# A change to a kernel

A Trainium2 kernel in raw Bass. Each change is traced through the code before it is run; then its result is given, and at the end why.

## The inputs

The reference program's inputs, by name, type and shape:

~~~text
x: float32 [8, 512, 256]
cond_8: float32 [8, 8]
L0_cond_skill_gate: float32 [8, 256, 1024]
L0_cond_skill_up: float32 [8, 256, 1024]
L0_cond_skill_down: float32 [8, 1024, 256]
L0_cond_shared_gate: float32 [256, 1024]
L0_cond_shared_up: float32 [256, 1024]
L0_cond_shared_down: float32 [1024, 256]
L1_cond_W_base: float32 [256, 256]
L1_cond_b_base: float32 [256]
L1_cond_As: float32 [8, 16, 256]
L1_cond_Bs: float32 [8, 256, 16]
~~~

## The kernel

This version passes the check below. Parts that the changes do not touch are left out, as marked.

~~~python
from contextlib import ExitStack
import concourse.bass as bass
from concourse import mybir
ALU = mybir.AluOpType
ACT = mybir.ActivationFunctionType
AX_X = mybir.AxisListType.X
F32 = mybir.dt.float32
F32R = mybir.dt.float32r
U32 = mybir.dt.uint32
P = 128
TOP_K = 2
MOE_SCALE = 1.0 / 12
LORA_SCALE = 32.0 / 16
GATE, UP = 0, 1
S2, S3, S4, S1, A11, A22, A12 = range(7)
B11, B21, B22, T1, T2, T3, T4 = range(7)
A21, B12 = S1, T1
BLOCKS_A = [[A11, A12], [A21, A22]]
BLOCKS_B = [[B11, B12], [B21, B22]]
PRODUCTS = [(0, A11, B11, True), (2, S1, T1, True), (3, S3, T3, True), (1, S2, T2, True),
            (0, A12, B21, False), (2, S4, B22, False), (3, A22, T4, False)]
NP = len(PRODUCTS)
BANKS = [0, 2, 3, 1]
def cond_resid_kernel(nc, x, cond, skill_gate, skill_up, skill_down, shared_gate, shared_up,
                      shared_down, w_base, b_base, lora_a, lora_b, out):
    B, S, H = x.shape
    E, _, I = skill_gate.shape
    R = lora_a.shape[1]
    HC = H // P
    IC = I // P
    PAIRS = IC // 2
    PW = 2 * P
    TT = S // P
    K = TOP_K * IC
    Q = B // 2
    NU = Q * PAIRS
    assert HC == 2 and TT == 4 and E * R == P and H == 256 and S == 512 and E == 8
    assert PAIRS == 4 and Q == 4
    L1_STEP = 5
    CONST_STEP = 3
    BW_STEP = 5
# ... lines 42 to 48 stand in the diff
    SEVEN = [1, 3, 5, 6, 7]
    FIRST_SEVEN = SEVEN[1:]
    WHOLE_FIRST = len(SEVEN) - len(FIRST_SEVEN)
    NS = len(SEVEN)
    HS = S // 2
    with ExitStack() as ctx:
        def sb(name, shape, dt=F32):
            return ctx.enter_context(nc.sbuf_tensor(name, shape, dt))
        def psum(name):
            return ctx.enter_context(nc.psum_tensor(name, [P, 512], F32))
        def sem(name):
            return ctx.enter_context(nc.semaphore(name))
        wide = sb("wide", [P, PAIRS, 2 * 2 * NP * P], F32R)
        sh_dn = sb("sh_dn", [P, 2 * PAIRS * 2 * H], F32R)
        xc = [sb(f"xc{n}", [P, 2 * NP * S], F32R) for n in range(2)]
        inner_s = [sb(f"inner_{n}", [P, 4, S], F32R) for n in ("hi", "lo")]
        raw01 = sb("raw01", [P, 2, 6 * PW])
        xbuf = sb("xbuf", [P, 12 * PW])
        post = sb("post", [P, 11 * S])
        stage = sb("stage", [P, 2, HC * S])
        b_t = sb("b_t", [P, H])
        w_id = sb("w_id", [P, HC * H])
        w_eff = sb("w_eff", [P, HC * H])
        bias = sb("bias", [P, H])
        bias_t = sb("bias_t", [P, HC])
        ident = sb("ident", [P, P])
        logits = sb("logits", [P, B, E])
        top = sb("top", [P, B, 8])
        top_e = sb("top_e", [P, B, 8], U32)
# ... lines 78 to 171 left out
        def ex_left(par, n_s, hl, part, n):
# ... lines 173 to 175 left out
            return ex_gu(hl, SEVEN[n_s] % PAIRS, part, c, p)
# ... lines 177 to 263 left out
        mul_done = sem("mul_done")
# ... lines 265 to 287 left out
        ex_s_made = sem("ex_s_made")
        ex_s_hi = sem("ex_s_hi")
        ex_s_split = sem("ex_s_split")
        gu_hi = sem("gu_hi")
        ex_t1_made = sem("ex_t1_made")
        ex_t_made = sem("ex_t_made")
        ex_t_hi = sem("ex_t_hi")
        ex_t_ready = sem("ex_t_ready")
        ident_zero = sem("ident_zero")
        ident_ready = sem("ident_ready")
        s1_made = sem("s1_made")
        s_made = sem("s_made")
        t_made = sem("t_made")
        v_done = sem("v_done")
        c22_done = sem("c22_done")
        x_rows = x.rearrange("b (p t) h -> b p t h", t=TT)
        out_rows = out.rearrange("b (p t) h -> b p t h", t=TT)
        sk_gate = skill_gate.rearrange("e (c p) i -> e p c i", p=P)
        sk_up = skill_up.rearrange("e (c p) i -> e p c i", p=P)
        sk_down = skill_down.rearrange("e (j c p) h -> e j p c h", p=P, c=2)
        FIRST = [0, 2, 1, 3]
        FIRST_DONE = [[0, 4, 1, 5], [2, 6, 3, 7]]
        def nth(u, t):
            return 4 * u + (FIRST[t] if u == 0 else t) + 1
        def blocks(u, part, t):
            return (FIRST_DONE[part][t] if u == 0 else 8 * u + 4 * part + t) + 1
        def matrix_no(u, part):
            return 2 * (u - PAIRS) + part
        def products(u, part, n):
            return 8 * PAIRS + NP * matrix_no(u, part) + n + 1
        def rights(q, n):
            return 4 if q == 0 else 4 + NP * (q - 1) + n
# ... lines 320 to 329 stand in the diff
            return sum(2 * pr < k for pr in sevens_of(first)) + (0 if first else b * NS - WHOLE_FIRST)
        def whole(b, k, first):
            now = k - 2 * sum(2 * pr < k for pr in sevens_of(first))
            return now if first else b * (K - 2 * NS) + 2 * WHOLE_FIRST + now
        def seven_no(b, n_s):
            return b * NS + n_s - WHOLE_FIRST
        block = ctx.enter_context(nc.Block())
        @block.sync
        def _(sp):
            sg = shared_gate.rearrange("(c p) i -> p c i", p=P)
            su = shared_up.rearrange("(c p) i -> p c i", p=P)
            sd = shared_down.rearrange("(j c p) h -> j p c h", p=P, c=2)
            def load_gate_up(j):
                cols = slice(j * PW, (j + 1) * PW)
                sp.dma_start(raw_part(j % 2, GATE), sg[:, :, cols]).then_inc(sh_landed[j], 16)
                sp.dma_start(raw_part(j % 2, UP), su[:, :, cols]).then_inc(sh_landed[j], 16)
            def load_down(j):
                sp.dma_start(raw_dn(j % 2).rearrange("p (c h) -> p c h", c=2), sd[j]).then_inc(dn_landed[j], 16)
            def load_routed(b, s, pairs):
                e = sp.value_load(top_e[0:1, b, s:s + 1], min_val=0, max_val=E - 1)
                gate = sk_gate[bass.ds(e, 1)].rearrange("e p c i -> (e p) c i")
                up = sk_up[bass.ds(e, 1)].rearrange("e p c i -> (e p) c i")
                down = sk_down[bass.ds(e, 1)].rearrange("e j p c h -> (e j) p c h")
                for j in pairs:
                    if s > 0:
                        sp.wait_ge(weights_ready, b * (TOP_K * PAIRS) + j + 1)
                    else:
                        sp.wait_ge(weights_ready, b * (TOP_K * PAIRS) - PAIRS + j + 1)
                    fill_slot(j, gate, up, down)
# ... lines 359 to 462 left out
            sp.wait_ge(ex_t_ready, 2)
# ... lines 464 to 531 left out
        def _(pool):
# ... lines 533 to 585 left out
            for u in range(NU):
# ... lines 587 to 593 left out
                if u == NU - 2:
                    pool.wait_ge(ex_t_ready, 1)
# ... lines 596 to 620 left out
            def sums_of_weights(b, n_s, b_first=False):
                s_, j = divmod(SEVEN[n_s], PAIRS)
                st = seven_no(b, n_s)
                pool.wait_ge(raw_landed[j], b * (48 * TOP_K) + 48 * (s_ + 1))
                if not (b_first and SEVEN[n_s] == FIRST_SEVEN[0]):
                    pool.wait_ge(ex_s_split, st)
                v = gu_of(raw[j]).rearrange("p g (c i) -> p g c i", c=HC)
                a11, a12 = v[:, :, 0, P:PW], v[:, :, 1, P:PW]
                a21, a22 = v[:, :, 0, 0:P], v[:, :, 1, 0:P]
                s1, s2, s3, s4 = (s_tmp[:, :, n, :] for n in (S1, S2, S3, S4))
                G.tensor_tensor(s1, a21, a22, ALU.add).then_inc(ex_s1_made, 1)
                G.tensor_tensor(s3, a11, a21, ALU.subtract)
                pool.wait_ge(ex_s1_made, 2 * st + 1)
                G.tensor_tensor(s2, s1, a11, ALU.subtract).then_inc(ex_s1_made, 1)
                pool.wait_ge(ex_s1_made, 2 * st + 2)
                G.tensor_tensor(s4, a12, s2, ALU.subtract).then_inc(ex_s_made, 1)
            def ex_c22(b, n_s):
                st = seven_no(b, n_s)
                pool.wait_ge(ex_v_done, st + 1)
                pool.wait_ge(ex_u1_done, st + 1)
                for part in (GATE, UP):
                    half = slice(part * HS, (part + 1) * HS)
                    last = G.tensor_tensor(ex_v[:, half], ex_v[:, half], ex_u1[:, half], ALU.add)
                last.then_inc(ex_c22_done, 1)
            def row(b, first, last):
                if first:
                    add_shared(Q - 1)
                    pool.wait_ge(sh_stored, 16 * B)
                    sums_of_weights(b, 1, True)
                else:
                    sums_of_weights(b, 1)
                    ex_c22(b, 0)
# ... lines 653 to 660 stand in the diff
                ex_c22(b, 4)
            row(0, True, False)
            with pool.Fori(1, B - 1) as i:
                row(i, False, False)
            row(B - 1, False, True)
        @block.tensor
        def _(pe):
            PASSES = [(0, 0), (0, 1), (1, 0)]
            def product(dst, left_, right_, start, stop, adds=False):
                for n, (a, b) in enumerate(PASSES):
                    last = pe.matmul(dst, left_[a], right_[b], start=start and n == 0,
                                     stop=stop and n == len(PASSES) - 1, skip_group_check=adds)
                return last
            def output(j, part, t, bank):
                for c in range(HC):
                    last = product(ring[bank][:], [left(j, hl, part, BLOCKS_A[t // 2][c]) for hl in range(2)],
                                   [right(0, hl, BLOCKS_B[c][t % 2]) for hl in range(2)], c == 0, c == HC - 1)
                last.then_inc(product_done, 1)
            def first_gate(r):
                for c in range(HC):
                    if r == 0:
                        pe.wait_ge(left_hi, c + 1)
                    pe.wait_ge(right_hi, 2 * r + c + 1)
                    for i, bank in ((0, 0), (1, 2)):
                        if r > 0 and c == 0:
                            pe.wait_ge(sh_gelu, i + 1)
                        pe.matmul(ring[bank][:], left(0, 0, GATE, BLOCKS_A[i][c]), right(0, 0, BLOCKS_B[c][r]),
                                  start=c == 0, stop=False)
                    if r == 0:
# ... lines 690 to 712 left out
            def outputs(u, part):
                for t in range(4):
# ... lines 715 to 718 left out
                    elif u == 1:
# ... lines 720 to 723 left out
            def matrix(u, part):
# ... lines 725 to 727 left out
                for n, (bank, a, b, opens) in enumerate(PRODUCTS):
# ... lines 729 to 735 left out
                    elif n in (1, 2):
# ... lines 737 to 740 left out
                    elif n == 3:
# ... lines 742 to 745 left out
                    elif n in (4, 5):
# ... lines 747 to 770 left out
                    last = pe.transpose(dst[:, t * P:(t + 1) * P], src[:, t, c * P:(c + 1) * P], ident[:])
                last.then_inc(turned, 1)
            pe.wait_ge(ident_ready, 1)
            for _ in range(13):
                pe.transpose(ring[3][:, 0:P], ident[:], ident[:])
            pe.wait_ge(x_landed[0], 16)
            for c in range(HC):
                turn(acc[0][c], x_nat, c)
            for _ in range(5):
                pe.transpose(ring[3][:, 0:P], ident[:], ident[:])
            first_unit()
            for u in range(1, NU):
                if u < PAIRS:
                    outputs(u, GATE)
                    shared_down_part(u - 1, 0)
                    outputs(u, UP)
                    shared_down_part(u - 1, 1)
                else:
                    matrix(u, GATE)
                    shared_down_part(u - 1, 0)
                    matrix(u, UP)
                    shared_down_part(u - 1, 1)
            def project(par, k, dst, part):
                j, p = k % IC // 2, k % 2
                for c in range(HC):
                    last = product(dst[:], [ex_gu(hl, j, part, c, p) for hl in range(2)],
                                   [x_cur(par, hl)[:, c * S:(c + 1) * S] for hl in range(2)],
                                   c == 0, c == HC - 1)
                return last
# ... lines 800 to 807 stand in the diff
                        pe.wait_ge(gelu_done, whole(b, k - 1, first))
                    elif n == 1:
                        pe.wait_ge(mul_done, whole(b, k - 1, first))
                    elif n == 2:
                        pe.wait_ge(mul_done, whole(b, k, first))
                    elif n == 3:
                        pe.wait_ge(ex_copied, 2 * st + 1)
                    elif n in (4, 5):
                        pe.wait_ge(ex_copied, 2 * st + n - 3)
                    else:
                        pe.wait_ge(ex_v_done, st + 1)
                    for part in (GATE, UP):
                        last = product(ring[bank][:, part * HS:(part + 1) * HS],
                                       [ex_left(par, n_s, hl, part, a_) for hl in range(2)],
                                       [ex_right(par, hl, b_) for hl in range(2)],
                                       opens and part == GATE and n != 3, True, True)
                    last.then_inc(ex_product, 1)
            def down_chunk(k, first):
                return 1 - k % 2 if k // 2 in sevens_of(first) else k % 2
            def down(b, k, first):
                j, p = k % IC // 2, down_chunk(k, first)
                pe.wait_ge(inner_ready, b * K + k + 1)
                for m in range(HC):
                    last = product(ps_acc[m][:], [ex_dn(hl, j, p, m) for hl in range(2)],
                                   [v[:, k % 4, :] for v in inner_s], k == 0, k == K - 1)
                    if k == K - 1 and m < HC - 1:
                        last.then_inc(sum_done, 1)
                last.then_inc(down_done, 1)
            def fold(b):
# ... lines 837 to 849 left out
            def down_last():
                b = B - 1
                def one(m, k, hl_w, hl_x):
                    return pe.matmul(ps_acc[m][:], ex_dn(hl_w, k % IC // 2, down_chunk(k, False), m), inner_s[hl_x][:, k % 4, :],
                                     start=False, stop=k == K - 1 and (hl_w, hl_x) == (0, 1))
                for m in range(HC):
                    for k in (K - 2, K - 1):
                        pe.wait_ge(inner_hi, b * K + k + 1)
                        one(m, k, 0, 0)
                        one(m, k, 1, 0)
                        pe.wait_ge(inner_ready, b * K + k + 1)
# ... lines 861 to 897 left out
            def row(b, par, first, steps=range(K)):
                for k in steps:
# ... lines 900 to 905 left out
                    if k // 2 in sevens_of(first):
                        if k % 2 == 0:
                            seven_products(b, par, k, SEVEN.index(k // 2), first)
# ... lines 909 to 913 left out
                    behind_seven = k // 2 - 1 in sevens_of(first) or (k < 2 and not first)
                    st = seventh(b, k, first)
                    if behind_seven:
                        if k % 2 == 0:
                            pe.wait_ge(ex_mul, 3 * st - 2)
                    elif k >= 2:
                        pe.wait_ge(gelu_done, whole(b, k - 1, first))
                    elif k == 0:
# ... lines 922 to 925 left out
                    if behind_seven:
                        pe.wait_ge(ex_c_done, 2 * st - 1 + k % 2)
                    elif k >= 2:
# ... lines 929 to 937 left out
                    if k == 1 and not first:
                        down(b - 1, K - 2, False)
                        down(b - 1, K - 1, False)
                    if k == 2:
                        pe.wait_ge(acc0_out, 2 * Q)
                    if k >= 2 and k // 2 - 1 not in sevens_of(first):
                        down(b, k - 2, first)
                    elif k > 2 and k % 2 == 1:
# ... lines 946 to 958 left out
            with pe.Fori(0, (B - 2) // 2) as i:
                row(i * 2 + 1, 1, False, range(TURN_STEP, K))
                row(i * 2 + 2, 0, False)
                row(i * 2 + 3, 1, False, range(TURN_STEP))
            row(B - 1, 1, False, range(TURN_STEP, K))
# ... lines 964 to 966 left out
        def _(act):
# ... lines 968 to 974 left out
            def split_sums(j):
                act.wait_ge(s_made, j + 1)
                act.wait_ge(product_done, 8 * (j + 1))
                take_hi(lefts(j, 0, slice(0, 2), S2, S1 + 1), s_tmp).then_inc(left_hi, 1)
# ... lines 979 to 1079 left out
            split_sums(0)
            for u in range(1, NU):
# ... lines 1082 to 1129 left out
                if q == 0:
                    split_sums(u)
# ... lines 1132 to 1149 left out
            def split_sums_w(b, par, n_s, b_first):
                st = seven_no(b, n_s)
                act.wait_ge(ex_s_made, st + 1)
                if not b_first or SEVEN[n_s] > FIRST_SEVEN[1]:
                    act.wait_ge(ex_product, (st - 1) * NP)
                take_hi(sums_w(par, n_s, 0), s_tmp).then_inc(ex_s_hi, 1)
            def ex_copy_out(b, k, n_s, first):
                st = seven_no(b, n_s)
                if first and SEVEN[n_s] == FIRST_SEVEN[0]:
                    act.wait_ge(turned_w, 1)
                    act.wait_ge(a_ready, 1)
                elif SEVEN[n_s] == L1_STEP // 2 + 1:
                    act.wait_ge(o_ready, b * 2)
                for n, to, bank in ((0, ring[1][:], 0), (1, ex_v, 2)):
                    act.wait_ge(ex_product, st * NP + n + 1)
                    if n == 0:
                        if k // 2 - 1 in sevens_of(first):
                            act.wait_ge(ex_u1_done, st)
                        else:
                            act.wait_ge(gelu_done, whole(b, k, first))
                    else:
                        act.wait_ge(ex_mul, 3 * st)
                    nc.scalar.copy(to, ring[bank][:]).then_inc(ex_copied, 1)
            def ex_copy_u1(n_s, b):
                st = seven_no(b, n_s)
                act.wait_ge(ex_product, st * NP + 4)
                nc.scalar.copy(ex_u1, ring[1][:]).then_inc(ex_u1_done, 1)
            def ex_gelu_of(b, k, n_s, first):
                st = seven_no(b, n_s)
                act.wait_ge(ex_product, st * NP + 5)
                act.wait_ge(mul_done, whole(b, k, first))
                gelu_of(gelu[0][:, 0:HS], ring[0][:, 0:HS]).then_inc(ex_gelu, 1)
                act.wait_ge(ex_c_done, 2 * st + 1)
                gelu_of(gelu[0][:, HS:S], ex_c12[:, 0:HS]).then_inc(ex_gelu, 1)
                act.wait_ge(ex_c_done, 2 * st + 2)
                act.wait_ge(ex_c22_done, st + 1)
                gelu_of(gelu[1].rearrange("p (t n) -> p t n", t=2), ex_c2[:, :, 0:HS]).then_inc(ex_gelu, 1)
            def ex_inner_hi(b, k, n_s):
                st = seven_no(b, n_s)
                for i in range(2):
                    act.wait_ge(ex_mul, 3 * st + 2 + i)
# ... lines 1191 to 1197 stand in the diff
                    if pr >= 2 * PAIRS:
                        if not last:
                            split_routed(b + 1, 0, pr - 2 * PAIRS, seven, down_done, b * K + 2 * pr - 6)
                    elif pr >= PAIRS:
                        split_routed(b, 1, pr - PAIRS, seven, down_done, b * K + 2 * pr - 6)
                    elif first:
                        split_routed(b, 0, pr, seven, product_done, products(NU - PAIRS + pr, UP, NP - 1))
                    else:
                        split_routed(b, 0, pr, seven, down_done, b * K + 2 * pr - 6)
                def split_sums(n_s):
                    if n_s < NS:
                        split_sums_w(b, par, n_s, first)
                    elif not last:
                        split_sums_w(b + 1, 1 - par, n_s - NS, False)
                def fold_hi():
                    act.wait_ge(w_eff_done, b + 1)
                    take_hi(w_eff_s[0], w_eff[:]).then_inc(w_eff_hi, 1)
                for k in range(K):
                    if k // 2 in sevens_of(first):
                        if k % 2 == 0:
                            n_s = SEVEN.index(k // 2)
                            if k // 2 - 1 in sevens_of(first):
                                ex_inner_hi(b, k - 2, n_s - 1)
# ... lines 1221 to 1232 stand in the diff
                    act.wait_ge(gate_done, whole(b, k, first) + 1)
                    if k < 2 and first:
                        act.wait_ge(sh_mul, 4 * (NU - 1) + k + 1)
                    elif k // 2 - 1 in sevens_of(first) or k < 2:
                        act.wait_ge(ex_mul, 3 * seventh(b, k, first))
                    else:
                        act.wait_ge(mul_done, whole(b, k - 1, first))
# ... lines 1240 to 1247 stand in the diff
                        if not first:
                            act.wait_ge(fold_done, b)
                        nc.scalar.activation(bw_s[0], b_t[:], ACT.Identity, scale=coef_now[:, par, TOP_K:TOP_K + 1])\
                            .then_inc(bw_hi, 1)
                    act.wait_ge(mul_done, whole(b, k, first) + 1)
                    if k >= 4 or not first:
                        act.wait_ge(down_done, b * K + k - 3)
                    else:
                        act.wait_ge(sh_down_done, 2 * NU - 1 + k // 2)
                    take_hi(inner_s[0][:, k % 4, :], inner[k % 2]).then_inc(inner_hi, 1)
                    if k == 1 and not first:
# ... lines 1259 to 1264 stand in the diff
                        act.wait_ge(layer1_landed, 6 * 16)
                        act.wait_ge(product_done, products(NU - 1, UP, NP - 1))
                        act.wait_ge(rights_stored, 32 * (Q - 1))
                        take_hi(a_s[0], a_nat).then_inc(a_hi, 1)
                    if k == X_STEP and not last:
                        act.wait_ge(xf_landed, b * 16 + 16)
                        if first:
                            act.wait_ge(sums_stored, 16)
                            take_hi(x_cur(1, 0), xf).then_inc(x_hi, 1)
                        else:
                            act.wait_ge(ex_product, (b * NS - WHOLE_FIRST) * NP)
                            take_hi(x_cur(1 - par, 0)[:, HS:S], xf[:, HS:S]).then_inc(x_hi, 1)
            row(0, 0, True, False)
            with act.Fori(0, (B - 2) // 2) as i:
                row(i * 2 + 1, 1, False, False)
                row(i * 2 + 2, 0, False, False)
            row(B - 1, 1, False, True)
            for n, (c, cols) in enumerate(LAST_PARTS):
                act.wait_ge(x1_done, (B - 1) * 2 + n + 1)
                take_hi(x1_s[0][:, c, cols], x1[:, c * S:(c + 1) * S][:, cols]).then_inc(x1_hi, 1)
        @block.vector
        def _(dve):
            V = nc.vector
            def take_lo(dst, src, hi):
                return V.tensor_tensor(dst, src, hi.bitcast(F32), ALU.subtract)
            def split_left(j):
                dve.wait_ge(left_hi, LEFT_BLOCKS[j])
                take_lo(lefts(j, 1, slice(0, 2), S1, A12 + 1), raw4(j), lefts(j, 0, slice(0, 2), S1, A12 + 1))\
                    .then_inc(left_ready, 1)
            def split_sums(j):
                dve.wait_ge(left_hi, LEFT_SUMS[j])
                take_lo(lefts(j, 1, slice(0, 2), S2, S1 + 1), s_tmp, lefts(j, 0, slice(0, 2), S2, S1 + 1))\
                    .then_inc(left_ready, 1)
            def split_shared_down(j):
                dve.wait_ge(sh_dn_hi, j + 1)
                take_lo(shared_down_pair(1, j), raw_dn(j % 2), shared_down_pair(0, j)).then_inc(sh_dn_ready, 1)
            def split_right(qn, n, src, done):
                dve.wait_ge(right_hi, done)
                if qn > 0 and n in (B11, B21, B22):
                    take_lo(both(right(qn, 1, n)), src, both(right(qn, 0, n))).then_inc(right_ready, 1)
                else:
                    take_lo(right(qn, 1, n), src, right(qn, 0, n)).then_inc(right_ready, 1)
            def turn_x(qn, r):
                dve.wait_ge(x_landed[r], 16 + 128 * qn)
                if qn > 1:
                    dve.wait_ge(right_hi, rights(qn - 1, NP))
                    dve.wait_ge(right_ready, rights(qn - 1, NP))
                dve.wait_ge(xt_stored[r], 32 * qn)
                blk = x_blk1 if qn == 1 and r == 1 else x_blk
                for c in range(HC):
                    V.transpose(xt(r, c), blk[:, c, :]).then_inc(xt_in, 1)
            def split_sums_x(to, b):
                dve.wait_ge(ex_t_hi, b + 1)
                take_lo(to[1], t_tmp, to[0]).then_inc(ex_t_ready, 1)
# ... lines 1319 to 1324 stand in the diff
            def mul_block(u, t, bank):
                dve.wait_ge(sh_gelu, nth(u, t))
                dve.wait_ge(product_done, blocks(u, UP, t))
                if u > 0:
                    dve.wait_ge(sh_inner_hi, 4 * (u - 1) + t + 1)
                V.tensor_tensor(i_t[t], g_t[t], ring[bank][:], ALU.mult).then_inc(sh_mul, 1)
            def sums(u, part):
                m = matrix_no(u, part)
                dve.wait_ge(product_done, products(u, part, 2))
                dve.wait_ge(copied, 2 * m + 2)
                V.tensor_tensor(v57, ring[3][:], v57, ALU.add).then_inc(v_done, 1)
                dve.wait_ge(product_done, products(u, part, 3))
                V.tensor_tensor(u1, ring[1][:], u1, ALU.add).then_inc(u1_done, 1)
            def off_diagonals(u, part):
                m = matrix_no(u, part)
                dve.wait_ge(u1_done, m + 1)
                for n in range(2):
                    to = (g_t if part == GATE else i_t)[1 + n]
                    dve.wait_ge(product_done, products(u, part, 5 + n))
                    if part == UP:
                        dve.wait_ge(sh_inner_hi, 4 * (u - 1) + 2 + n)
                    V.tensor_tensor(to, ring[2 + n][:], u1, ALU.add).then_inc(c_done, 1)
            def shared_mul(u, t):
                dve.wait_ge(sh_gelu, 4 * u + t + 1)
                m = matrix_no(u, UP)
                if t == 0:
                    dve.wait_ge(product_done, products(u, UP, 4))
                    dve.wait_ge(sh_inner_hi, 4 * (u - 1) + 1)
                    V.tensor_tensor(i_t[0], g_t[0], ring[0][:], ALU.mult).then_inc(sh_mul, 1)
# ... lines 1354 to 1426 left out
            split_sums(0)
            for u in range(1, NU):
# ... lines 1429 to 1431 left out
                if q > 0:
                    sums(u, GATE)
# ... lines 1434 to 1451 left out
                if u == PAIRS:
                    split_sums(PAIRS - 1)
# ... lines 1454 to 1468 left out
                if q > 0:
                    sums(u, UP)
# ... lines 1471 to 1477 left out
                else:
# ... lines 1479 to 1484 left out
                    if u < PAIRS - 1:
                        split_sums(u)
# ... lines 1487 to 1504 left out
            def layer1_sum(b):
                dve.wait_ge(base_landed, b * 16 + 16)
                for m in range(HC):
                    if m < HC - 1:
                        dve.wait_ge(sum_done, b + 1)
                    else:
                        dve.wait_ge(down_done, b * K + K)
                    V.tensor_tensor(x1[:, m * S:(m + 1) * S], ps_acc[m][:], base[:, m * S:(m + 1) * S],
                                    ALU.add).then_inc(x1_done, 1)
            def layer1_lo(b):
                dve.wait_ge(x1_hi, b * 2 + 2)
                take_lo(x1_s[1], x1.rearrange("p (c s) -> p c s", c=HC), x1_s[0]).then_inc(x1_ready, 1)
            def fold_lo(b):
                dve.wait_ge(w_eff_hi, b + 1)
                take_lo(w_eff_s[1], w_eff[:], w_eff_s[0]).then_inc(w_eff_ready, 1)
            def turn_output(b):
                dve.wait_ge(out_landed, b * 128)
                dve.wait_ge(o_t_done, b * 2 + 2)
                V.transpose(stage[:, 0, :], post[:, 0:2 * S]).then_inc(o_ready, 2)
            def split_sums_w(b, par, n_s):
                dve.wait_ge(ex_s_hi, seven_no(b, n_s) + 1)
                take_lo(sums_w(par, n_s, 1), s_tmp, sums_w(par, n_s, 0)).then_inc(ex_s_split, 1)
            def ex_inner(par, s, to, g, up):
                V.scalar_tensor_tensor(out=to, in0=g, scalar=coef_now[:, par, s:s + 1], in1=up,
                                       op0=ALU.mult, op1=ALU.mult).then_inc(ex_mul, 1)
            def inner_rest(b, k):
                dve.wait_ge(inner_hi, b * K + k + 2)
                at = slice(k % 4, k % 4 + 2)
                take_lo(inner_s[1][:, at, :], inner_both, inner_s[0][:, at, :]).then_inc(inner_ready, 2)
# ... lines 1534 to 1540 stand in the diff
                    inner_rest_of(b, k - 2, 0)
                dve.wait_ge(ex_product, st * NP + 3)
                dve.wait_ge(ex_copied, 2 * st + 2)
# ... lines 1544 to 1551 stand in the diff
                dve.wait_ge(ex_product, st * NP + 6)
                dve.wait_ge(ex_u1_done, st + 1)
                V.tensor_tensor(ex_c12, ring[2][:], ex_u1, ALU.add).then_inc(ex_c_done, 1)
                dve.wait_ge(ex_product, st * NP + 7)
                V.tensor_tensor(ex_c21, ring[3][:], ex_u1, ALU.add).then_inc(ex_c_done, 1)
                dve.wait_ge(ex_gelu, 3 * st + 2)
                dve.wait_ge(ex_c_done, 2 * st + 1)
                ex_inner(par, s, inner[0][:, HS:S], gelu[0][:, HS:S], ex_c12[:, HS:S])
                dve.wait_ge(ex_gelu, 3 * st + 3)
                dve.wait_ge(ex_c_done, 2 * st + 2)
                dve.wait_ge(ex_mul, 3 * st + 2)
# ... lines 1563 to 1569 stand in the diff
                        split_routed(b, pr // PAIRS, pr % PAIRS, pr in sevens_of(first))
                    elif not last:
                        split_routed(b + 1, 0, pr - 2 * PAIRS, pr - 2 * PAIRS in SEVEN)
                def split_sums(n_s):
                    if n_s < NS:
                        split_sums_w(b, par, n_s)
                    elif not last:
                        split_sums_w(b + 1, 1 - par, n_s - NS)
                def fold_sum():
                    dve.wait_ge(fold_done, b + 1)
                    dve.wait_ge(w_id_done, HC)
                    V.tensor_tensor(w_eff[:], ps_misc[0][:], w_id[:], ALU.add).then_inc(w_eff_done, 1)
                def rest_of_x():
                    dve.wait_ge(x_hi, b + 2)
                    cols = slice(0, 2 * S) if first else slice(HS, S)
                    take_lo(x_cur(1 - par, 1)[:, cols], xf[:, cols], x_cur(1 - par, 0)[:, cols]).then_inc(x_ready, 1)
                for k in range(K):
# ... lines 1587 to 1602 stand in the diff
                    dve.wait_ge(gelu_done, whole(b, k, first) + 1)
                    dve.wait_ge(up_done, whole(b, k, first) + 1)
                    if k % 2 == 0 and not (k == 0 and first):
                        dve.wait_ge(inner_ready, b * K + k)
                    if k == 0:
                        if first:
                            dve.wait_ge(coef_done, 2)
                            V.tensor_copy(coef_now[:, 0, :], coef[:, 0, :]).then_inc(coef_ready, 1)
                        dve.wait_ge(coef_ready, b + 1)
                    if first and k < 2:
                        dve.wait_ge(sh_inner_hi, 4 * (NU - 1) + k + 1)
                    V.scalar_tensor_tensor(out=inner[k % 2], in0=gelu[k % 2], scalar=coef_now[:, par, s:s + 1],
                                           in1=ring[2 + k % 2][:], op0=ALU.mult, op1=ALU.mult)\
                        .then_inc(mul_done, 1)
                    if k == 1 and not first:
# ... lines 1618 to 1625 stand in the diff
                                               in1=bw_s[0].bitcast(F32), op0=ALU.mult, op1=ALU.subtract)\
                            .then_inc(bw_ready, 1)
                    if k == X1_LO_STEP and not first:
                        layer1_lo(b - 1)
                    if k % 2 == 1 and (k // 2 + 1 not in sevens_of(first) or (last and k + 3 == K)):
                        inner_rest(b, k - 1)
                    if k == L1_STEP and not first:
                        turn_output(b - 1)
                    if first and k == 1:
                        acc1_to_stage(Q - 1)
                    if k == CONST_STEP and first:
                        layer1_constants()
                    if k == X_STEP and not last:
                        rest_of_x()
                    if k == W_EFF_STEP:
                        fold_sum()
                    if k == COEF_STEP and not last:
                        V.tensor_copy(coef_now[:, 1 - par, :], coef[:, b + 1, :]).then_inc(coef_ready, 1)
            def last_lo(n):
                c, cols = LAST_PARTS[n]
                dve.wait_ge(x1_hi, (B - 1) * 2 + n + 1)
                take_lo(x1_s[1][:, c, cols], x1[:, c * S:(c + 1) * S][:, cols], x1_s[0][:, c, cols])\
                    .then_inc(x1_ready, 1)
            row(0, 0, True, False)
            with dve.Fori(0, (B - 2) // 2) as i:
                row(i * 2 + 1, 1, False, False)
                row(i * 2 + 2, 0, False, False)
            row(B - 1, 1, False, True)
            dve.wait_ge(base_landed, B * 16)
            for c in range(HC):
                if c == 0:
                    dve.wait_ge(sum_done, B)
                else:
                    dve.wait_ge(down_done, B * K)
# ... lines 1660 to 1691 left out
~~~

## The check

Each version is built for the chip and then run in the instruction-level simulator with its race detector on. The run must end, and the outputs must be finite and agree with the reference within bounds. A version can fail by a data race, a semaphore race, a deadlock, NaN or inf, wrong values, a read of memory that it has not written, or a refusal by the build. The simulator fills memory that was never written with NaN and refuses most reads of bytes that still belong to an earlier tile.

## Change 1, to the kernel above

~~~diff
--- before.py
+++ after.py
@@ -42,7 +42,7 @@
     COEF_STEP = 9
     FOLD_STEP = 8
     W_EFF_STEP = 9
-    W_EFF_LO_STEP = 10
+    W_EFF_LO_STEP = 2
     X_STEP = 8
     X1_LO_STEP = 4
     TURN_STEP = 7
@@ -320,10 +320,9 @@
         LEFT_BLOCKS = [3, 4, 6, 8]
         LEFT_SUMS = [5, 7, 9, 10]
         LAST_PARTS = [(c, slice(h * S // 2, (h + 1) * S // 2)) for c in range(2) for h in range(2)]
-        SPLIT_FIRST = {0: 2, 4: 3, 5: 4, 8: 5, 9: 6, 12: 7, 14: 8}
-        SPLIT_LATER = {0: 1, 2: 2, 4: 3, 5: 4, 8: 5, 9: 6, 12: 7, 14: 8}
-        SUMS_FIRST = {4: 1, 6: 2, 9: 3, 12: 4}
-        SUMS_LATER = {0: 0, 4: 1, 6: 2, 9: 3, 12: 4}
+        SPLIT_AT = {0: 2, 4: 3, 5: 4, 6: 5, 9: 6, 10: 7, 12: 8, 14: 9}
+        SUMS_FIRST = {4: 1, 8: 2, 9: 3, 12: 4}
+        SUMS_LATER = {0: 0, 4: 1, 8: 2, 9: 3, 12: 4}
         def sevens_of(first):
             return FIRST_SEVEN if first else SEVEN
         def seventh(b, k, first):
@@ -653,8 +652,8 @@
                 sums_of_weights(b, 2)
                 ex_c22(b, 1)
                 sums_of_weights(b, 3)
+                sums_of_weights(b, 4)
                 ex_c22(b, 2)
-                sums_of_weights(b, 4)
                 ex_c22(b, 3)
                 if not last:
                     sums_of_weights(b + 1, 0)
@@ -800,8 +799,10 @@
             def seven_products(b, par, k, n_s, first):
                 st = seven_no(b, n_s)
                 for n, (bank, a_, b_, opens) in enumerate(PRODUCTS):
-                    if n == 1 and first:
-                        pe.wait_ge(ex_t_ready, 1)
+                    if n == 1:
+                        pe.wait_ge(ex_s_split, st + 1)
+                        if first:
+                            pe.wait_ge(ex_t_ready, 1)
                     if n < 3 and k // 2 - 1 in sevens_of(first):
                         pe.wait_ge([ex_mul, ex_c_done, ex_c_done][n], [3 * st - 2, 2 * st - 1, 2 * st][n])
                     elif n == 0:
@@ -1191,7 +1192,6 @@
                     act.wait_ge(down_done, b * K + k + i - 3)
                     take_hi(inner_s[0][:, k % 4 + i, :], inner[i]).then_inc(inner_hi, 1)
             def row(b, par, first, last):
-                split_at = SPLIT_FIRST if first else SPLIT_LATER
                 sums_at = SUMS_FIRST if first else SUMS_LATER
                 def split_pair(pr):
                     seven = pr % (2 * PAIRS) in sevens_of(first and pr < 2 * PAIRS)
@@ -1221,12 +1221,10 @@
                             ex_copy_out(b, k, n_s, first)
                             if k in sums_at:
                                 split_sums(sums_at[k])
-                            if k in split_at:
-                                split_pair(split_at[k])
-                            if k == W_EFF_LO_STEP:
-                                fold_hi()
                             ex_copy_u1(n_s, b)
                             ex_gelu_of(b, k, n_s, first)
+                            if k in SPLIT_AT:
+                                split_pair(SPLIT_AT[k])
                             if k // 2 + 1 not in sevens_of(first):
                                 ex_inner_hi(b, k, n_s)
                         continue
@@ -1240,8 +1238,8 @@
                     gelu_of(gelu[k % 2], ring[k % 2][:]).then_inc(gelu_done, 1)
                     if k in sums_at:
                         split_sums(sums_at[k])
-                    if k in split_at:
-                        split_pair(split_at[k])
+                    if k in SPLIT_AT:
+                        split_pair(SPLIT_AT[k])
                     if k == (BW_STEP if first else 0):
                         act.wait_ge(b_t_done, 1)
                         act.wait_ge(coef_ready, b + 1)
@@ -1259,6 +1257,8 @@
                         layer1_hi(b - 1)
                     if k == L1_STEP and not first:
                         add_bias(b - 1)
+                    if k == W_EFF_STEP:
+                        fold_hi()
                     if first and k == 1:
                         acc0_to_stage(Q - 1)
                     if first and k == CONST_STEP:
@@ -1319,6 +1319,7 @@
             def split_routed(b, s, j, seven):
                 dve.wait_ge(weights_hi, b * (TOP_K * PAIRS) + PAIRS * s + j + 1)
                 if seven:
+                    dve.wait_ge(ex_s_made, seven_no(b, SEVEN.index(s * PAIRS + j)) + 1)
                     take_lo(but_a21(ex_all(1, j)), but_a21(raw[j]), but_a21(ex_all(0, j))).then_inc(weights_ready, 1)
                 else:
                     take_lo(ex_all(1, j), raw[j], ex_all(0, j)).then_inc(weights_ready, 1)
@@ -1534,7 +1535,7 @@
             def inner_rest_of(b, k, i):
                 dve.wait_ge(inner_hi, b * K + k + i + 1)
                 take_lo(inner_s[1][:, k % 4 + i, :], inner[i], inner_s[0][:, k % 4 + i, :]).then_inc(inner_ready, 1)
-            def ex_seven(b, par, k, n_s, behind_seven, ends):
+            def ex_seven(b, par, k, n_s, behind_seven, sums):
                 st = seven_no(b, n_s)
                 s = k // IC
                 if behind_seven:
@@ -1544,8 +1545,10 @@
                 V.tensor_tensor(ex_v, ring[3][:], ex_v, ALU.add).then_inc(ex_v_done, 1)
                 if behind_seven:
                     inner_rest_of(b, k - 2, 1)
-                elif not ends:
+                else:
                     inner_rest(b, k - 2)
+                if sums is not None:
+                    split_sums_w(b, par, sums)
                 dve.wait_ge(ex_gelu, 3 * st + 1)
                 dve.wait_ge(inner_ready, b * K + k)
                 ex_inner(par, s, inner[0][:, 0:HS], gelu[0][:, 0:HS], ring[0][:, HS:S])
@@ -1563,7 +1566,6 @@
                 ex_inner(par, s, inner[1].rearrange("p (t n) -> p t n", t=2),
                          gelu[1].rearrange("p (t n) -> p t n", t=2), ex_c2[:, :, HS:S])
             def row(b, par, first, last):
-                split_at = SPLIT_FIRST if first else SPLIT_LATER
                 sums_at = SUMS_FIRST if first else SUMS_LATER
                 def split_pair(pr):
                     if pr < 2 * PAIRS:
@@ -1587,16 +1589,16 @@
                     s = k // IC
                     if k // 2 in sevens_of(first):
                         if k % 2 == 0:
-                            ex_seven(b, par, k, SEVEN.index(k // 2), k // 2 - 1 in sevens_of(first), last and k + 2 == K)
-                            if k == W_EFF_LO_STEP:
-                                fold_lo(b)
-                            if k in sums_at:
-                                split_sums(sums_at[k])
-                            if k in split_at and not (last and k + 2 == K):
-                                split_pair(split_at[k])
+                            ex_seven(b, par, k, SEVEN.index(k // 2), k // 2 - 1 in sevens_of(first),
+                                     sums_at.get(k))
+                            if k == W_EFF_LO_STEP and not first:
+                                fold_lo(b - 1)
+                            if k in SPLIT_AT and not (last and k + 2 == K):
+                                split_pair(SPLIT_AT[k])
                             if last and k + 2 == K:
                                 inner_rest_of(b, k, 0)
                                 inner_rest_of(b, k, 1)
+                                fold_lo(b)
                             elif k // 2 + 1 not in sevens_of(first):
                                 inner_rest(b, k)
                         continue
@@ -1618,8 +1620,8 @@
                         layer1_sum(b - 1)
                     if k in sums_at:
                         split_sums(sums_at[k])
-                    if k in split_at:
-                        split_pair(split_at[k])
+                    if k in SPLIT_AT:
+                        split_pair(SPLIT_AT[k])
                     if k == (BW_STEP if first else 0):
                         dve.wait_ge(bw_hi, b + 1)
                         V.scalar_tensor_tensor(out=bw_s[1], in0=b_t[:], scalar=coef_now[:, par, TOP_K:TOP_K + 1],
~~~

### Trace

1. Hunks in order.
- `W_EFF_LO_STEP` goes from 10 to 2 (`w_eff_s[1]`).
- One table `SPLIT_AT` replaces two; weight-sum tables move entry 2 from k=6 to k=8.
- Pool: `sums_of_weights(b, 4)` now precedes `ex_c22(b, 2)` (`s_tmp`, `ex_s_made`).
- PE: new wait `ex_s_split >= st + 1` at product n=1.
- ACT: `split_at` goes; `split_pair` follows `ex_gelu_of`; `fold_hi` moves to k=9.
- DVE `split_routed`: new wait on `ex_s_made` for a seven pair.
- DVE `ex_seven`: parameter `ends` becomes `sums`; a sums split enters mid-body.
- DVE row: `fold_lo(b - 1)` at k=2, `fold_lo(b)` at the end of the last row, splits by `SPLIT_AT`.

2. Numbers. K=16, PAIRS=4. `SEVEN`=[1,3,5,6,7] gives seven steps k=2,6,10,12,14, and k=6,10,12,14 in row 0. `seven_no` is 5b+n_s-1, so row 0 uses 0..3 for n_s=1..4 and row 1 starts at 4.

3. Is every pair split once and in order? Old row 0 split 2..8, and later rows 1..8, pair 8 being pair 0 of the next row. Now each row splits 2..9, where 9 is pair 1 of the next row, and no row splits pair 1 itself. Row 0 hands row 1 pairs 0 and 1. In the last row `not last` drops 8, and 9 is skipped on DVE by the k+2==K test and on ACT by `if not last`. So `weights_ready` advances in the same order.

4. Are the weights ready before use? Pair 2 (k=4) is split at 0, pair 3 (k=6) at 4, pair 4 (k=8) at 5, pair 5 (k=10) at 6, pair 6 (k=12) at 9, pair 7 (k=14) at 10. Each precedes its step. The PE's own `weights_ready` waits are left out.

5. Can a split overwrite weights in use? Slots repeat every four pairs, and ACT waits `down_done >= b*K + 2*pr - 6`. For pr=9 that is b*16+12: chunks 0..11, which cover pair 5. For pr=8 it is 10, covering pair 4; for pr=7 it is 8, covering pair 3. The formula protects the slot wherever the call stands.

6. Can ACT hang on those waits?
- At k=14, `ex_inner_hi(b, 14)` already waits `b * K + k + i - 3` = 11 and 12, so 12 for pr=9 at the same step adds nothing.
- At k=12, 10 means chunks 8 and 9, whose `inner_ready` comes from `inner_rest(b, k - 2)` inside `ex_seven` at k=10. The PE lines placing these downs (909 to 913) are left out; they need nothing from ACT after k=12's gelu.
- At k=10, 8 means chunks 6 and 7, ready at the end of DVE k=6.
- At k=0 of a later row, pr=2 waits b*16-2, chunks up to 13 of the previous row; `ex_seven` at k=14 made them ready, and only K-2 and K-1 are postponed to PE k=1.

7. Weight sums, run by hand for a middle row. DVE splits n_s=0 at k=0, 1 at 4, 2 at 8, 3 at 9, 4 at 12. Pool makes n_s only after `ex_s_split >= st`, so `s_tmp` has been read by ACT and DVE before it is rewritten.
- sums(2) follows `ex_c22(b, 0)` and needs the split at k=4.
- sums(3) follows `ex_c22(b, 1)` and needs the split at k=8.
- sums(4) needs the split at k=9, which DVE does before k=10, so `ex_c22(b, 2)`, needed by gelu at k=10, is not held in a circle.
- sums(b+1, 0) needs the split at k=12, before `ex_c22(b, 4)` is needed at k=14.

8. Does the split at k=12 inside `ex_seven` deadlock? DVE waits `ex_s_hi`, which ACT gives right after `ex_copy_out`. That needs `ex_product` n=0,1 and `ex_mul >= 3 * st`, all earlier muls. ACT's `ex_s_made` comes from sums(4), after DVE k=9. DVE's later `ex_gelu` waits lie behind it, and ACT needs `ex_c_done` only afterwards. No cycle is found.

9. Is the sums buffer free? ACT waits `ex_product >= (st - 1) * NP`. For n_s=4 that means all seven products of n_s=2 (k=10); for n_s=3, those of n_s=1 (k=6). The mapping of `sums_w` is left out; this wait is unchanged and fits two slots.

10. Does the PE still read sums after they are split? Pair 9 is now split before sums 0, and pair 5 (k=6) before sums 2 (k=8), so `weights_ready` no longer covers sums. Product n=0 takes A11,B11; n=1 takes S1, the first sum. The new `pe.wait_ge(ex_s_split, st + 1)` stands before n=1. In row 0, n_s=1 has st=0 and waits 1, the first split. Splits for k=10, 12, 14 occur at DVE k=8, 9 and within k=12, none waiting on the waiting product.

11. Pool reads `raw[j]`, and SP reloads it after `weights_ready`. Does a reload race with those reads? Before, the sums split stood ahead of the pair split. Now pair 5 at k=6 precedes it, but `split_routed` waits `ex_s_made` first. For pr=9 the call is `split_routed(b + 1, 0, 1, True)`, and `SEVEN.index(1)`=0 gives 5(b+1): sums(b+1, 0). For pr=7 it is n_s=4, made before `ex_c22(b, 2)`, which `ex_seven` at k=10 consumes before the split. For pr=5 it is n_s=2, ahead of `ex_c22(b, 1)`. For pr=3 and 6 the sums split runs first in the same step. All are reachable.

12. Do the raw loads arrive? Pair 7 waits `weights_ready` of pair 3 (k=4), pair 1 of the next row that of pair 5 (k=6). Pool already had to wait for the latter ahead of `ex_c22(b, 4)`. SP's other ordering is left out.

13. The fold. DVE `fold_sum` at k=9 gives `w_eff_done`; ACT `fold_hi` at k=9 waits for it. DVE's earlier k=9 waits, `ex_s_hi` and `weights_hi`, are met by ACT earlier in k=9. `fold_lo(b - 1)` at k=2 waits `w_eff_hi >= b`, given in the previous row. Next `fold_sum` at k=9 rewrites `w_eff` only after DVE passed that wait, so ACT's read has ended. `fold_hi(b)` rewrites `w_eff_s[0]` after `fold_lo(b-1)`, and after layer 1 of b-1, whose output `add_bias(b - 1)` takes at k=5.

14. Does layer 1 of b-1 find `w_eff_ready`? It also needs `x1_ready`, given by `layer1_lo` at k=4, after k=2. Its exact PE wait is left out. Counts: rows 1..B-1 give B-1, and `fold_lo(b)` at the end of the last row gives the B-th. Row 0 has k=2 outside its sevens and also the `not first` guard.

15. `ends` removal: at the last k=14, `behind_seven` holds, since pair 6 is a seven, so the old `elif` was never decisive there. Operands are those of existing calls; no engine or memory legality changes.

16. Weighing: no fault is found. The riskiest new access is SP's reload of `raw[1]` after pair 5 is split at k=6 ahead of its sums split, closed by `dve.wait_ge(ex_s_made, seven_no(b, SEVEN.index(s * PAIRS + j)) + 1)`. Next is the PE's read of sums, closed by its `ex_s_split` wait. Residual risk lies in unseen PE and SP order, where a deadlock would be likeliest. The forecast is a pass.

Verdict before the run: it passes the check (chance of passing: 82 in 100).

### Result

The version passed the check.

## Why change 1 passed

A near version failed with a data race:

~~~text
RaceCondition: Single-core race (core 0)
READ(xc1) without proper synchronization with prior op WRITE(xc1) which is Activation instruction #265, but this READ is only synchronized with Activation instructions through #264.
Prior Instruction I-5832 : ACT TensorCopy wait:S[ex_s_made]>=2 out=[dt.float32r@xc1_set+2048:[[7168, 128], [1, 1024]]] in=[dt.float32@stage_set+1024:[[2048, 128], [1, 1024]]]  update:S[ex_s_hi]++1
[cut]
~~~

From that version to this one:

~~~diff
--- before.py
+++ after.py
@@ -800,6 +800,8 @@
                 st = seven_no(b, n_s)
                 for n, (bank, a_, b_, opens) in enumerate(PRODUCTS):
-                    if n == 1 and first:
-                        pe.wait_ge(ex_t_ready, 1)
+                    if n == 1:
+                        pe.wait_ge(ex_s_split, st + 1)
+                        if first:
+                            pe.wait_ge(ex_t_ready, 1)
                     if n < 3 and k // 2 - 1 in sevens_of(first):
                         pe.wait_ge([ex_mul, ex_c_done, ex_c_done][n], [3 * st - 2, 2 * st - 1, 2 * st][n])
~~~

The place that the message names is the first-row seven at k=10 (n_s=2). `SPLIT_AT` moves pair 5 to k=6, while the sums tables move sums 2 to k=8. A signal that pair 5 is split therefore no longer implies that its sums are split. In the earlier kernel sums 2 was split at k=6, before pair 5 at k=8.

At k=10 the PE's product n=0 waits `gelu_done` to `whole(0, 9, True)`, 9 - 2 = 7. The seventh gelu is that of k=8 (k=0 to 5 give six). ACT issues `split_sums` just after that gelu. For n=1, `mul_done` also reaches only 7, the multiply of k=8, which DVE does before its own sums split. Product n=1 is the first to read a sum, S1.

`pe.wait_ge(ex_s_split, st + 1)` closes this: DVE increments `ex_s_split` after waiting on ACT's `ex_s_hi`, so hi and lo parts are both written.

The near version lacked only that wait. Its message names the ACT copy with `S[ex_s_made]>=2` (st=1, n_s=2) into xc1, instruction #265, with the read ordered only through #264; #264 is likely the k=8 gelu. The reader is likely product n=1, as its line is cut. The rule, that a read needs proper synchronization with its writer, comes from the message.

On a chip. No chip run of this version is shown, and a pass in the simulator leaves that open.

The trace in hindsight. Step 10 decided it: it saw that pair 5's split had moved ahead of sums 2, and closed the read with `pe.wait_ge(ex_s_split, st + 1)` before n=1. It did not trace why the other waits fall short: both `gelu_done` and `mul_done` stop at 7, at k=8. Step 16 ranked the raw reload above this read; the near run bears out the second-ranked one. Steps 4, 6, 9, 12 and 14 rest partly on left-out lines, as does step 10's view of `weights_ready`. The pass settles the deadlock and ordering doubts for this simulator only; the raw reload without its new `ex_s_made` wait was not run.

To carry over. When a change retimes two splits whose order had let one signal cover both, recount the reader's remaining waits to the exact instruction they prove, and check for a wait on the later write before its first read.
